# A change to a kernel

A Trainium2 kernel in raw Bass. Each change is traced through the code before it is run; then its result is given, and at the end why.

## The inputs

From the reference program:

~~~python
kernel_name = 'mk_conv_preact_d1_conv_nchw128_r4_928f8c'
_drawn_inputs = setup_inputs
def setup_inputs(seed: int=0):
    np.random.seed(seed)
    _w = jnp.asarray
    def _rec_inputs():
        import jax
        import jax.numpy as jnp
        _gk = jax.random.key(seed)
        x = -7.109e-05 + 0.9999 * jax.random.normal(jax.random.fold_in(_gk, 1), (8, 32, 64, 64), jnp.float32)
        return x
    x = _rec_inputs()
    def _L0_conv_setup():
        import jax, jax.numpy as jnp
        import numpy as np
        B, C, H, W = (8, 32, 64, 64)
        KERNELS = [1, 3, 5]
        def _dwconv(x, w, k):
            return jax.lax.conv_general_dilated(x, w, window_strides=(1, 1), padding=[(k // 2, k // 2), (k // 2, k // 2)], dimension_numbers=('NCHW', 'OIHW', 'NCHW'), feature_group_count=x.shape[1])
        key = jax.random.key(seed)
        ks = jax.random.split(key, 5)
        x = jax.random.normal(ks[0], (B, C, H, W), jnp.float32)
        w1 = jax.random.normal(ks[1], (4 * C, 1, 1, 1), jnp.float32) * 0.2
        w3 = jax.random.normal(ks[2], (4 * C, 1, 3, 3), jnp.float32) * 0.1
        w5 = jax.random.normal(ks[3], (4 * C, 1, 5, 5), jnp.float32) * 0.05
        w_proj = jax.random.normal(ks[4], (4 * C, 12 * C, 1, 1), jnp.float32) * 0.02
        return {'x': x, 'w1': w1, 'w3': w3, 'w5': w5, 'w_proj': w_proj}
    _L0_conv_all = _L0_conv_setup()
    _L0_conv_in = {k: v for k, v in _L0_conv_all.items() if k in ('w1', 'w3', 'w5', 'w_proj')}
    del _L0_conv_all
    return {'x': x, 'L0_conv_w1': _L0_conv_in['w1'], 'L0_conv_w3': _L0_conv_in['w3'], 'L0_conv_w5': _L0_conv_in['w5'], 'L0_conv_w_proj': _L0_conv_in['w_proj']}
def setup_inputs(seed=0):
    import zlib
    import numpy as np
    out = dict(_drawn_inputs(seed))
    spreads = {}
    factors = {}
    for name, (base, spread) in spreads.items():
        noise = np.random.default_rng([zlib.crc32(name.encode()), seed]).standard_normal(out[name].shape)
        drawn = base * np.exp(spread * noise) if base else spread * noise
        out[name] = jnp.asarray(drawn.astype(out[name].dtype))
    for name, factor in factors.items():
        out[name] = (out[name] * factor).astype(out[name].dtype)
    return out
~~~

## The kernel

This version passes the check below.

~~~python
from contextlib import ExitStack
import concourse.bass as bass
from concourse import mybir
ALU = mybir.AluOpType
ACT = mybir.ActivationFunctionType
F32 = mybir.dt.float32
F32R = mybir.dt.float32r
B, C, H, W = 8, 32, 64, 64
PH, PW = H // 2, W // 2
P = 4 * C
HALF = P // 2
PAIRS = B // 2
EPS = 1e-5
BANK_ROWS = 512 // PW
BANKS = PH // BANK_ROWS
PITCH = PW + 2
G_ROWS = PH + 4
G_SIZE = G_ROWS * PITCH + 4
S_SIZE = PH * PITCH + 4
INNER = [(0, -1), (0, 1)] + [(dy, dx) for dy in (-1, 1) for dx in (-1, 0, 1)] + [(0, 0)]
RING = [(dy, dx) for dy in range(-2, 3) for dx in range(-2, 3) if max(abs(dy), abs(dx)) == 2]
POOL_TAPS = [(0, 2), (-2, -2), (-2, 2), (2, -2), (2, 2), (-2, -1), (2, 1), (-1, -2)]
POOL_N = [6, 6, 6, 6, 7, 7, 7, 8]
POOL_OF = [POOL_TAPS[:n] for n in POOL_N]
DVE_FIRST = (0, -2)
DVE_OF = [[DVE_FIRST] + [t for t in RING if t not in POOL_OF[b] + [DVE_FIRST]]
          for b in range(B)]
N_INNER = len(INNER)
N_PROD = [len(taps) - 1 for taps in POOL_OF]
PROD_SIZE = max((PH - abs(dy)) * (PW - abs(dx)) for taps in POOL_OF for dy, dx in taps[1:])
LATE = tuple(range(8))
N_PADS = 7
PRODS = 10
TOP = BANK_ROWS + 1
WARM = (7, 2, 2, 9)
CHUNK = 3
CHUNKS = N_INNER // CHUNK
ACT_SCALED = 6
PARTS = 4
STATS = 12
COLS = 2 + PAIRS - 1
SUMS = 3
SLOTS = 4
HELD = 3
AREAS = 3
ADD_X_AT = {(b + AREAS, 0): b for b in range(B - AREAS)}
ADD_X_AT[(7, 4)] = 5
RING_AFTER_HIGH = {2: 0, 3: 1, 4: 2, 5: 3, 6: 4, 7: 6}
COMBINE_AT = {(0, 8): (1, 1, 2), (1, 0): (2, 2, PAIRS)}
RING_AFTER_WLO = {6: 5}
NEXT_IMAGE_AT = 3
INV_STD_AT = {(0, 2): (3, 2, 3), (1, 2): (4, 3, COLS)}
def products_before(b):
    return sum(N_PROD[:b])
def steps_before(b):
    return sum(len(DVE_OF[n]) - 1 for n in range(b))
def w5_col(tap):
    return (tap[0] + 2) * 5 + tap[1] + 2
W3_AT, W1_AT = 25, 34
N_COEF = 35
def w3_col(tap):
    return W3_AT + (tap[0] + 1) * 3 + tap[1] + 1
def span(d, lo, hi):
    return max(lo, -d), min(hi, PH - d)
def build(nc, x, w1, w3, w5, wp, out):
    with ExitStack() as ctx:
        def sb(name, shape, dt):
            return ctx.enter_context(nc.sbuf_tensor(name, shape, dt))
        def ps(name, shape):
            return ctx.enter_context(nc.psum_tensor(name, shape, F32))
        def sem(name):
            return ctx.enter_context(nc.semaphore(name))
        X = sb("X", [P, PAIRS, PH, W], F32)
        Y = sb("Y", [P, 2, PH, PW, 2], F32)
        G = sb("G", [P, SLOTS, G_SIZE], F32)
        HI = sb("HI", [P, SLOTS, S_SIZE], F32R)
        LO = sb("LO", [P, SLOTS, S_SIZE], F32R)
        RING_SUM = sb("RING_SUM", [P, SUMS, PH, PW], F32)
        PROD = sb("PROD", [P, PRODS, PROD_SIZE], F32)
        F = sb("F", [P, 2, PH * PW], F32)
        wp_sb = sb("wp_sb", [P, 3 * P], F32)
        w_sb = sb("w_sb", [P, N_COEF], F32)
        coef = sb("coef", [P, N_COEF], F32)
        wpT = sb("wpT", [P, 3, P], F32)
        weff = sb("weff", [P, N_INNER, P], F32)
        whi = sb("whi", [P, N_INNER, P], F32R)
        wlo = sb("wlo", [P, N_INNER, P], F32R)
        ident = sb("ident", [P, P], F32)
        ident_ph = sb("ident_ph", [P, P], F32)
        same = sb("same", [P, P], F32)
        mask = sb("mask", [P, PARTS], F32)
        XS = sb("XS", [P, 2, PH * PW], F32)
        stp = sb("stp", [P, 2, STATS], F32)
        spread = sb("spread", [P, 2, PARTS, STATS], F32)
        wp_ph = sb("wp_ph", [P, 3, P], F32)
        avg = sb("avg", [P, P], F32)
        mean = sb("mean", [P, PAIRS], F32)
        mhalf = sb("mhalf", [P, COLS], F32)
        st = sb("st", [P, PAIRS, 4, 6], F32)
        agg = sb("agg", [P, PAIRS, 2], F32)
        agg1 = sb("agg1", [P, 2, 2], F32)
        dev = sb("dev", [P, PAIRS], F32)
        dev2 = sb("dev2", [P, PAIRS], F32)
        vare = sb("vare", [P, COLS], F32)
        rstd = sb("rstd", [P, COLS], F32)
        nbias = sb("nbias", [P, COLS], F32)
        YP = ps("YP", [P, AREAS, PH * PW])
        ACC = ps("ACC", [P, PH, PW])
        WT_PS, SMALL = YP[:, 2, 0:512], YP[:, 2, 512:1024]
        COEF_PS = SMALL[:, 200:200 + N_COEF]
        SPREAD_PS = [YP[:, 1, 512 * n:512 * n + PARTS * STATS] for n in range(2)]
        COMB = [bank[:, 400:400 + 2 * PAIRS].rearrange("p (t s) -> p t s", s=2) for bank in (SMALL, SMALL, WT_PS, WT_PS)]
        x_loaded = [None] + [sem(f"x_loaded{t}") for t in range(1, PAIRS)]
        image_loaded = [sem(f"image_loaded{b}") for b in range(2)]
        xs_loaded = [sem(f"xs_loaded{n}") for n in range(3)]
        wp_loaded, w_loaded = sem("wp_loaded"), sem("w_loaded")
        coef_ready, coef_copied = sem("coef_ready"), sem("coef_copied")
        stat_const, part_stats, spread_done = sem("stat_const"), sem("part_stats"), sem("spread_done")
        spread_summed, agg1_done = sem("spread_summed"), sem("agg1_done")
        low_zero = sem("low_zero")
        const_step, pads_zero = sem("const_step"), sem("pads_zero")
        permuted, hi_top, hi_bottom = sem("permuted"), sem("hi_top"), sem("hi_bottom")
        wt_ready, wpT_ready = sem("wt_ready"), sem("wpT_ready")
        pool_scaled = sem("pool_scaled")
        w5_scaled, weff_step = sem("w5_scaled"), sem("weff_step")
        whi_ready, wlo_ready = sem("whi_ready"), sem("wlo_ready")
        bn_done, agg_done, comb_done = sem("bn_done"), sem("agg_done"), sem("comb_done")
        stat_step, rstd_done, stats_ready = sem("stat_step"), sem("rstd_done"), sem("stats_ready")
        mean_copied, dev_ready, dev2_ready = sem("mean_copied"), sem("dev_ready"), sem("dev2_ready")
        g_ready, hi_ready = sem("g_ready"), sem("hi_ready")
        neg_ready = sem("neg_ready")
        lo_ready = [sem(f"lo_ready{b}") for b in range(B)]
        first_prod, prod_ready, prod_added = sem("first_prod"), sem("prod_ready"), sem("prod_added")
        acc_step, late_done, f_ready = sem("acc_step"), sem("late_done"), sem("f_ready")
        last_bank = sem("last_bank")
        inner_done, conv_done, y_copied = sem("inner_done"), sem("conv_done"), sem("y_copied")
        half_added, last_added, stored = sem("half_added"), sem("last_added"), sem("stored")
        row_added = [sem(f"row_added{b}") for b in range(B - 2)]
        def image(tile, b, at, rows):
            size = rows * PITCH
            return tile[:, b % SLOTS, at:at + size].rearrange("p (r c) -> p r c", c=PITCH)
        def g_image(b, r0=0, r1=PH):
            return image(G, b, (2 + r0) * PITCH, r1 - r0)[:, :, 2:PITCH]
        def g_tap(b, tap, full=False):
            dy, dx = tap
            v = image(G, b, (2 + dy) * PITCH + 2 + dx, PH)[:, :, 0:PW]
            (r0, r1), (c0, c1) = ((0, PH), (0, PW)) if full else (span(dy, 0, PH), span(dx, 0, PW))
            return v[:, r0:r1, c0:c1]
        def part(tile, tap):
            (r0, r1), (c0, c1) = span(tap[0], 0, PH), span(tap[1], 0, PW)
            return tile[:, r0:r1, c0:c1]
        def prod(b, k):
            (r0, r1), (c0, c1) = span(POOL_OF[b][k + 1][0], 0, PH), span(POOL_OF[b][k + 1][1], 0, PW)
            return PROD[:, (products_before(b) + k) % PRODS, 0:(r1 - r0) * (c1 - c0)].rearrange("p (r c) -> p r c", c=c1 - c0)
        def s_image(tile, b, r0=0, r1=PH):
            return image(tile, b, r0 * PITCH, r1 - r0)[:, :, 2:PITCH]
        def of5(tap):
            return coef[:, w5_col(tap):w5_col(tap) + 1]
        block = ctx.enter_context(nc.Block())
        def col(b):
            return b if b < 2 else b // 2 + 1
        def load_image(eng, b, s):
            for i in range(2):
                p0 = HALF * (b % 2) + C * i
                src = x[b].rearrange("c (h i) w -> i c h w", i=2)[i]
                eng.dma_start(X[p0:p0 + C, b // 2, :, :], src).then_inc(s, 16)
        def load_parts(eng, b, c0, c1, s):
            src = x[b].rearrange("c (k r) w -> (c k) (r w)", k=PARTS)
            eng.dma_start(XS[:, b, c0:c1], src[:, c0:c1]).then_inc(s, 16)
        def store_rows(eng, b, i, r0, r1):
            p0 = HALF * (b % 2) + C * i
            dst = out[b].rearrange("c (h i) w -> i c h w", i=2)[i]
            eng.dma_start(dst[:, r0:r1, :], X[p0:p0 + C, b // 2, r0:r1, :]).then_inc(stored, 16)
        @block.sync
        def _(sp):
            load_parts(sp, 0, 0, 512, xs_loaded[0])
            load_parts(sp, 0, 512, 1024, xs_loaded[1])
            load_image(sp, 0, image_loaded[0])
            load_parts(sp, 1, 0, 1024, xs_loaded[2])
            load_image(sp, 1, image_loaded[1])
            for b in range(2, B):
                load_image(sp, b, x_loaded[b // 2])
            def store(b, r0, r1):
                for i in range(2):
                    store_rows(sp, b, i, r0, r1)
            for b in range(B - 2):
                sp.wait_ge(row_added[b], 16)
                store(b, 0, PH)
            for half in range(2):
                sp.wait_ge(half_added, half + 1)
                store(B - 2, half * BANK_ROWS, (half + 1) * BANK_ROWS)
            for half in range(2):
                sp.wait_ge(last_added, 2 * half + 2)
                store_rows(sp, B - 1, 0, half * BANK_ROWS, (half + 1) * BANK_ROWS)
            sp.wait_ge(stored, 16 * (2 * B + 4))
        @block.gpsimd
        def _(pool):
            pool.memset(ident[:, :], 0.0).then_inc(const_step, 1)
            pool.memset(avg[:, :], 0.0).then_inc(const_step, 1)
            pool.wait_ge(const_step, 2)
            pool.affine_select(out=ident[:, :], in_=ident[:, :], compare_op=ALU.not_equal, fill=1.0,
                               base=0, pattern=[[-1, P]], channel_multiplier=1).then_inc(const_step, 1)
            pool.affine_select(out=avg[:, :], in_=avg[:, :], compare_op=ALU.not_equal, fill=0.5,
                               base=0, pattern=[[-1, P]], channel_multiplier=1).then_inc(const_step, 1)
            pool.memset(same[:, :], 0.0).then_inc(stat_const, 1)
            for k in range(PARTS):
                pool.wait_ge(stat_const, k + 1)
                v = same[:, :].rearrange("p (n c) -> p n c", c=C)
                pool.affine_select(out=v, in_=v, compare_op=ALU.not_equal, fill=1.0, base=-k,
                                   pattern=[[0, P // C], [-PARTS, C]], channel_multiplier=1).then_inc(stat_const, 1)
            a = avg[:, :].rearrange("p (b i c) -> p b i c", b=2, i=2)
            for i in range(2):
                pool.wait_ge(const_step, 4 + i)
                pool.affine_select(out=a[:, :, i, :], in_=a[:, :, i, :], compare_op=ALU.not_equal, fill=0.5,
                                   base=-C * (1 - i), pattern=[[-HALF, 2], [-1, C]],
                                   channel_multiplier=1).then_inc(const_step, 1)
            pool.memset(mhalf[:, :], -0.5).then_inc(const_step, 1)
            def inv_std(n, a, b):
                pool.wait_ge(const_step, 7)
                pool.wait_ge(stat_step, n)
                pool.tensor_tensor(rstd[:, a:b], vare[:, a:b], mhalf[:, a:b], ALU.pow).then_inc(rstd_done, 1)
            def low_image(b):
                pool.wait_ge(hi_ready, b + 1)
                if b == 0:
                    pool.wait_ge(hi_top, 2)
                    pool.wait_ge(hi_bottom, 1)
                    pool.wait_ge(g_ready, 2)
                    pool.wait_ge(pads_zero, N_PADS)
                    pool.tensor_tensor(s_image(LO, b), g_image(b), s_image(HI, b).bitcast(F32),
                                       ALU.subtract).then_inc(lo_ready[0], 1)
                else:
                    pool.wait_ge(pads_zero, N_PADS)
                    pool.wait_ge(neg_ready, b)
                    at, size = 2 * PITCH + 2, PH * PITCH - 2
                    pool.dma_start(LO[:, b % SLOTS, 2:2 + size], G[:, b % SLOTS, at:at + size],
                                   accum_op=ALU.add).then_inc(lo_ready[b], 16)
            def sum_products(b):
                pool.wait_ge(first_prod, b + 1)
                for k in range(N_PROD[b]):
                    if k == NEXT_IMAGE_AT and b + 1 < B:
                        low_image(b + 1)
                    pool.wait_ge(prod_ready, products_before(b) + k + 1)
                    if k > 0:
                        pool.wait_ge(prod_added, products_before(b) + k)
                    dst = part(RING_SUM[:, b % SUMS, :, :], POOL_OF[b][k + 1])
                    pool.tensor_tensor(dst, dst, prod(b, k), ALU.add).then_inc(prod_added, 1)
                    if (b, k) in ADD_X_AT:
                        add_x(ADD_X_AT[b, k])
                    if (b, k) in INV_STD_AT:
                        inv_std(*INV_STD_AT[b, k])
            def add_x(b):
                p0, t = HALF * (b % 2), b // 2
                pool.wait_ge(y_copied, 2 * (b + 1))
                pool.dma_start(X[p0:p0 + HALF, t, :, :].rearrange("p h w -> p (h w)"),
                               Y[p0:p0 + HALF, t % 2, :, :, :].rearrange("p h w j -> p (h w j)"),
                               accum_op=ALU.add).then_inc(row_added[b], 16)
            inv_std(1, 0, 1)
            pool.wait_ge(wpT_ready, 1)
            pool.wait_ge(coef_copied, 1)
            for n in range(ACT_SCALED, N_INNER):
                pool.tensor_scalar(weff[:, n, :], wpT[:, 2, :], of5(INNER[n]), None, ALU.mult).then_inc(pool_scaled, 1)
            pool.wait_ge(whi_ready, CHUNKS)
            for k in range(CHUNKS):
                taps = slice(k * CHUNK, (k + 1) * CHUNK)
                pool.tensor_tensor(wlo[:, taps, :], weff[:, taps, :],
                                   whi[:, taps, :].bitcast(F32), ALU.subtract).then_inc(wlo_ready, 1)
                if k == 0:
                    pool.wait_ge(part_stats, 5)
                    pool.tensor_tensor(spread[:, 1, :, :], stp[:, 1, None, :].to_broadcast([P, PARTS, STATS]),
                                       mask[:, :, None].to_broadcast([P, PARTS, STATS]), ALU.mult).then_inc(spread_done, 1)
            low_image(0)
            inv_std(2, 1, 2)
            for b in range(B):
                sum_products(b)
            pool.wait_ge(y_copied, 2 * (B - 1))
            for half in range(2):
                rows = slice(half * BANK_ROWS, (half + 1) * BANK_ROWS)
                xr = X[0:HALF, PAIRS - 1, rows, :].rearrange("p h w -> p (h w)")
                yr = Y[0:HALF, (PAIRS - 1) % 2, rows, :, :].rearrange("p h w j -> p (h w j)")
                pool.tensor_tensor(xr, xr, yr, ALU.add).then_inc(half_added, 1)
        @block.scalar
        def _(act):
            act.dma_start(wp_sb[:, :], wp.rearrange("o c a b -> o (c a b)")).then_inc(wp_loaded, 16)
            act.dma_start(w_sb[:, 0:W3_AT], w5.rearrange("c a h w -> c (a h w)")).then_inc(w_loaded, 16)
            act.dma_start(w_sb[:, W3_AT:W1_AT], w3.rearrange("c a h w -> c (a h w)")).then_inc(w_loaded, 16)
            act.dma_start(w_sb[:, W1_AT:N_COEF], w1.rearrange("c a h w -> c (a h w)")).then_inc(w_loaded, 16)
            def copy_wpT(k):
                act.activation(wpT[:, k, :].rearrange("p (j i o) -> p j i o", j=2, i=2),
                               WT_PS[:, k * P:(k + 1) * P].rearrange("p (i j o) -> p j i o", j=2, i=2),
                               ACT.Copy).then_inc(wpT_ready, 1)
            act.wait_ge(wt_ready, 1)
            copy_wpT(2)
            act.wait_ge(coef_ready, 1)
            act.activation(coef[:, :], COEF_PS, ACT.Copy).then_inc(coef_copied, 1)
            copy_wpT(1)
            act.wait_ge(wpT_ready, 1)
            act.wait_ge(coef_copied, 1)
            def scale_w5(n0, n1):
                for n in range(n0, n1):
                    act.activation(weff[:, n, :], wpT[:, 2, :], ACT.Copy,
                                   scale=of5(INNER[n])).then_inc(w5_scaled, 1)
            scale_w5(0, CHUNK)
            def high_half(r0, r1, j, done):
                src = X[0:HALF, 0, r0:r1, :].rearrange("p h (w j) -> p h w j", j=2)[:, :, :, j]
                act.activation(s_image(HI, 0, r0, r1)[HALF * j:HALF * (j + 1)], src, ACT.Identity,
                               bias=nbias[0:HALF, 0:1], scale=rstd[0:HALF, 0:1]).then_inc(done, 1)
            def normalise(b, r0, r1, done):
                if b >= SLOTS:
                    act.wait_ge(f_ready, b - SLOTS + 1)
                    act.wait_ge(lo_ready[b - SLOTS], 16 if b > SLOTS else 1)
                t, p0 = b // 2, HALF * (b % 2)
                rows = X[p0:p0 + HALF, t, r0:r1, :].rearrange("p h (w j) -> p h w j", j=2)
                for j in range(2):
                    act.activation(g_image(b, r0, r1)[HALF * j:HALF * (j + 1)], rows[:, :, :, j], ACT.Identity,
                                   bias=nbias[p0:p0 + HALF, col(b):col(b) + 1],
                                   scale=rstd[p0:p0 + HALF, col(b):col(b) + 1]).then_inc(done, 1)
            def split(b):
                act.wait_ge(g_ready, 2 * b + 2)
                if b >= SLOTS:
                    act.wait_ge(inner_done, b - SLOTS + 1)
                act.activation(s_image(HI, b), g_image(b), ACT.Copy).then_inc(hi_ready, 1)
                act.wait_ge(hi_ready, b + 1)
                act.activation(s_image(LO, b), s_image(HI, b).bitcast(F32), ACT.Copy,
                               scale=-1.0).then_inc(neg_ready, 1)
            def copy_y(b):
                act.wait_ge(conv_done, b + 1)
                if b >= 4:
                    act.wait_ge(row_added[b - 4], 16)
                p0 = HALF * (b % 2)
                for j in range(2):
                    act.activation(Y[p0:p0 + HALF, b // 2 % 2, :, :, j],
                                   YP[HALF * j:HALF * (j + 1), b % AREAS, :].rearrange("p (h w) -> p h w", w=PW),
                                   ACT.Copy).then_inc(y_copied, 1)
            def products(b):
                if b - SUMS in LATE:
                    act.wait_ge(f_ready, b - SUMS + 1)
                elif b > SUMS:
                    act.wait_ge(acc_step, steps_before(b - SUMS) + 1)
                act.activation(RING_SUM[:, b % SUMS, :, :], g_tap(b, POOL_OF[b][0], True), ACT.Copy,
                               scale=of5(POOL_OF[b][0])).then_inc(first_prod, 1)
                for k in range(N_PROD[b]):
                    if k == NEXT_IMAGE_AT and b + 1 < B:
                        prepare(b + 1)
                    if products_before(b) + k >= PRODS:
                        act.wait_ge(prod_added, products_before(b) + k - PRODS + 1)
                    act.activation(prod(b, k), g_tap(b, POOL_OF[b][k + 1]), ACT.Copy,
                                   scale=of5(POOL_OF[b][k + 1])).then_inc(prod_ready, 1)
            def prepare(b):
                if b in (1, 2, 4):
                    act.wait_ge(stats_ready, {1: 2, 2: 3, 4: COLS}[b])
                if b == 1:
                    act.wait_ge(image_loaded[1], 32)
                normalise(b, 0, PH, g_ready)
                split(b)
            act.wait_ge(pads_zero, N_PADS)
            act.wait_ge(image_loaded[0], 32)
            act.wait_ge(stats_ready, 1)
            high_half(0, TOP, 0, hi_top)
            scale_w5(CHUNK, ACT_SCALED)
            copy_wpT(0)
            high_half(TOP, PH, 0, hi_bottom)
            high_half(TOP, PH, 1, hi_ready)
            normalise(0, 0, PH, g_ready)
            act.wait_ge(g_ready, 2)
            for b in range(B):
                if b >= AREAS:
                    copy_y(b - AREAS)
                products(b)
            copy_y(B - 3)
            copy_y(B - 2)
            for half in range(2):
                act.wait_ge(last_added, 2 * half + 2)
                store_rows(act, B - 1, 1, half * BANK_ROWS, (half + 1) * BANK_ROWS)
        @block.vector
        def _(dve):
            def permute(dst, src):
                dve.tensor_copy(dst.rearrange("p (j i c) -> p j i c", j=2, i=2),
                                src.rearrange("p (i j c) -> p j i c", i=2, j=2)).then_inc(permuted, 1)
            dve.memset(LO[:, SLOTS - 1, :].bitcast(F32), 0.0).then_inc(low_zero, 1)
            for tile, n in ((HI, SLOTS), (LO, SLOTS - 1)):
                v = tile[:, 0:n, 0:PH * PITCH].rearrange("p b (r c) -> p b r c", c=PITCH)
                dve.memset(v[:, :, :, 0:2].bitcast(F32), 0.0).then_inc(pads_zero, 1)
                dve.memset(tile[:, 0:n, PH * PITCH:S_SIZE].bitcast(F32), 0.0).then_inc(pads_zero, 1)
            v = G[:, :, 0:G_ROWS * PITCH].rearrange("p b (r c) -> p b r c", c=PITCH)
            dve.memset(v[:, :, 2:PH + 2, 0:2], 0.0).then_inc(pads_zero, 1)
            dve.memset(G[:, :, 0:2 * PITCH], 0.0).then_inc(pads_zero, 1)
            dve.memset(G[:, :, (PH + 2) * PITCH:G_SIZE], 0.0).then_inc(pads_zero, 1)
            dve.wait_ge(const_step, 3)
            permute(ident_ph[:, :], ident[:, :])
            dve.tensor_reduce(mask[:, :], ident[:, :].rearrange("p (c k) -> p k c", k=PARTS), mybir.AxisListType.X,
                              ALU.add).then_inc(part_stats, 1)
            def bn(t):
                dve.wait_ge(x_loaded[t], 64)
                for q in range(4):
                    rows = X[:, t, q * PH // 4:(q + 1) * PH // 4, :].rearrange("p h w -> p (h w)")
                    dve.bn_stats(st[:, t, q, :], rows).then_inc(bn_done, 1)
            def part_bn(b, n):
                if b == 0 or n == 0:
                    dve.wait_ge(xs_loaded[n + 2 * b], 16)
                dve.bn_stats(stp[:, b, 6 * n:6 * n + 6], XS[:, b, 512 * n:512 * (n + 1)]).then_inc(part_stats, 1)
            def part_variance(b):
                dve.wait_ge(spread_summed, b + 1)
                dve.bn_aggr(agg1[:, b, :], SPREAD_PS[b]).then_inc(agg1_done, 1)
                dve.wait_ge(agg1_done, b + 1)
                dve.tensor_scalar(vare[:, b:b + 1], agg1[:, b, 1:2], EPS, None, ALU.add).then_inc(stat_step, 1)
            def part_bias(b):
                dve.wait_ge(rstd_done, b + 1)
                dve.tensor_scalar(nbias[:, b:b + 1], agg1[:, b, 0:1], rstd[:, b:b + 1], -1.0,
                                  ALU.mult, ALU.mult).then_inc(stats_ready, 1)
            def aggregate(t):
                dve.wait_ge(bn_done, 4 * t)
                dve.bn_aggr(agg[:, t, :], st[:, t, :, :].rearrange("p q s -> p (q s)")).then_inc(agg_done, 1)
            def variance(n, a, b):
                dve.wait_ge(comb_done, n)
                dve.tensor_copy(mean[:, a:b], COMB[a][:, a:b, 0]).then_inc(mean_copied, 1)
                dve.tensor_tensor(dev[:, a:b], agg[:, a:b, 0], COMB[a][:, a:b, 0], ALU.subtract).then_inc(dev_ready, 1)
                dve.wait_ge(dev_ready, n)
                for t in range(a, b):
                    dve.tensor_scalar(dev2[:, t:t + 1], dev[:, t:t + 1], dev[:, t:t + 1], EPS,
                                      ALU.mult, ALU.add).then_inc(dev2_ready, 1)
                dve.wait_ge(dev2_ready, b - 1)
                dve.tensor_tensor(vare[:, a + 1:b + 1], dev2[:, a:b], COMB[a][:, a:b, 1], ALU.add).then_inc(stat_step, 1)
            def bias(n, a, b):
                dve.wait_ge(rstd_done, n + 2)
                dve.wait_ge(mean_copied, n)
                for t in range(a, b):
                    dve.tensor_scalar(nbias[:, t + 1:t + 2], mean[:, t:t + 1], rstd[:, t + 1:t + 2], -1.0,
                                      ALU.mult, ALU.mult).then_inc(stats_ready, 1)
            def add_w3(*taps):
                for n in taps:
                    if n < ACT_SCALED:
                        dve.wait_ge(w5_scaled, n + 1)
                    else:
                        dve.wait_ge(pool_scaled, n - ACT_SCALED + 1)
                    dve.scalar_tensor_tensor(weff[:, n, :], wpT[:, 1, :], coef[:, w3_col(INNER[n]):w3_col(INNER[n]) + 1],
                                             weff[:, n, :], ALU.mult, ALU.add).then_inc(weff_step, 1)
            def cast_w(k):
                taps = slice(k * CHUNK, (k + 1) * CHUNK)
                dve.wait_ge(weff_step, (k + 1) * CHUNK + (k == CHUNKS - 1))
                dve.tensor_copy(whi[:, taps, :], weff[:, taps, :]).then_inc(whi_ready, 1)
            dve.wait_ge(wp_loaded, 16)
            for k in range(3):
                permute(wp_ph[:, k, :], wp_sb[:, k * P:(k + 1) * P])
            part_bn(0, 0)
            part_bn(0, 1)
            dve.wait_ge(part_stats, 3)
            dve.tensor_tensor(spread[:, 0, :, :], stp[:, 0, None, :].to_broadcast([P, PARTS, STATS]),
                              mask[:, :, None].to_broadcast([P, PARTS, STATS]), ALU.mult).then_inc(spread_done, 1)
            part_variance(0)
            dve.wait_ge(wpT_ready, 2)
            dve.wait_ge(coef_copied, 1)
            add_w3(0, 1, 2)
            part_bias(0)
            cast_w(0)
            dve.wait_ge(stats_ready, 1)
            dve.wait_ge(image_loaded[0], 32)
            dve.wait_ge(pads_zero, N_PADS)
            dve.tensor_scalar(s_image(HI, 0, 0, TOP)[HALF:P],
                              X[0:HALF, 0, 0:TOP, :].rearrange("p h (w j) -> p h w j", j=2)[:, :, :, 1],
                              rstd[0:HALF, 0:1], nbias[0:HALF, 0:1], ALU.mult, ALU.add).then_inc(hi_top, 1)
            add_w3(3, 4, 5)
            cast_w(1)
            add_w3(6, 7, 8)
            dve.wait_ge(weff_step, N_INNER)
            dve.wait_ge(wpT_ready, 3)
            dve.scalar_tensor_tensor(weff[:, N_INNER - 1, :], wpT[:, 0, :], coef[:, W1_AT:W1_AT + 1],
                                     weff[:, N_INNER - 1, :], ALU.mult, ALU.add).then_inc(weff_step, 1)
            cast_w(2)
            part_bn(1, 0)
            part_bn(1, 1)
            def add_tap(b, k):
                tap, last = DVE_OF[b][k], len(DVE_OF[b]) - 1
                steps, f_image = steps_before(b), F[:, b % 2, :].rearrange("p (h w) -> p h w", w=PW)
                if k > 0:
                    dve.wait_ge(acc_step, steps + k)
                if k == 0 and b in LATE:
                    if b > 0:
                        dve.wait_ge(f_ready, b)
                    dve.wait_ge(g_ready, 2 * b + 2)
                    dve.tensor_scalar(ACC[:, :, :], g_tap(b, tap, True), of5(tap), None,
                                      ALU.mult).then_inc(acc_step, 1)
                elif k == 0:
                    dve.wait_ge(f_ready, b)
                    dve.wait_ge(prod_added, products_before(b + 1))
                    dve.scalar_tensor_tensor(ACC[:, :, :], g_tap(b, tap, True), of5(tap), RING_SUM[:, b % SUMS, :, :],
                                             ALU.mult, ALU.add).then_inc(acc_step, 1)
                elif k < last:
                    dve.scalar_tensor_tensor(part(ACC, tap), g_tap(b, tap), of5(tap), part(ACC, tap),
                                             ALU.mult, ALU.add).then_inc(acc_step, 1)
                elif b in LATE:
                    dve.scalar_tensor_tensor(part(ACC, tap), g_tap(b, tap), of5(tap), part(ACC, tap),
                                             ALU.mult, ALU.add).then_inc(late_done, 1)
                    dve.wait_ge(late_done, LATE.index(b) + 1)
                    if b >= 2:
                        dve.wait_ge(conv_done, b - 1)
                    dve.wait_ge(prod_added, products_before(b + 1))
                    dve.tensor_tensor(f_image, ACC[:, :, :], RING_SUM[:, b % SUMS, :, :], ALU.add).then_inc(f_ready, 1)
                else:
                    if b >= 2:
                        dve.wait_ge(conv_done, b - 1)
                    dve.scalar_tensor_tensor(f_image, g_tap(b, tap, True), of5(tap), ACC[:, :, :],
                                             ALU.mult, ALU.add).then_inc(f_ready, 1)
            between = {(0, 1): lambda: part_variance(1), (0, 2): lambda: part_bias(1), (0, 3): lambda: (bn(1), aggregate(1)),
                       (0, 4): lambda: (variance(1, 1, 2), bn(2), aggregate(2)), (0, 5): lambda: bias(1, 1, 2),
                       (0, 6): lambda: (bn(3), aggregate(3)), (0, 7): lambda: variance(2, 2, PAIRS),
                       (0, 9): lambda: bias(2, 2, PAIRS)}
            for b in range(B):
                for k in range(len(DVE_OF[b])):
                    add_tap(b, k)
                    if (b, k) in between:
                        between[b, k]()
            for half in range(2):
                dve.wait_ge(last_bank, half + 1)
                r0 = half * BANK_ROWS
                for j in range(2):
                    xr = X[HALF:P, PAIRS - 1, r0:r0 + BANK_ROWS, :].rearrange("p h (w j) -> p h w j", j=2)[:, :, :, j]
                    yr = YP[HALF * j:HALF * (j + 1), (B - 1) % AREAS, r0 * PW:(r0 + BANK_ROWS) * PW].rearrange("p (h w) -> p h w", w=PW)
                    dve.tensor_tensor(xr, yr, xr, ALU.add).then_inc(last_added, 1)
        @block.tensor
        def _(pe):
            def keep_warm(tile, n):
                nc.tensor.matmul(YP[:, 0, 0:n], tile, tile, start=True, stop=True)
            pe.wait_ge(const_step, 3)
            for _ in range(WARM[0]):
                keep_warm(ident[:, :], P)
            for k in range(3):
                pe.wait_ge(permuted, k + 2)
                mm = nc.tensor.transpose(WT_PS[:, k * P:(k + 1) * P], wp_ph[:, k, :], ident[:, :])
            mm.then_inc(wt_ready, 1)
            def sum_parts(b):
                pe.wait_ge(spread_done, b + 1)
                if b == 0:
                    pe.wait_ge(stat_const, PARTS + 1)
                nc.tensor.matmul(SPREAD_PS[b], same[:, :], spread[:, b, :, :].rearrange("p k s -> p (k s)"),
                                 start=True, stop=True).then_inc(spread_summed, 1)
            def combine(n, a, b):
                pe.wait_ge(const_step, 6)
                pe.wait_ge(agg_done, b - 1)
                nc.tensor.matmul(COMB[a][:, a:b, :].rearrange("p t s -> p (t s)"), avg[:, :],
                                 agg[:, a:b, :].rearrange("p t s -> p (t s)"),
                                 start=True, stop=True).then_inc(comb_done, 1)
            def tap_matmuls(b, n, w, tile, start=False, banks=range(BANKS)):
                dy, dx = INNER[n]
                c0, c1 = (0, PW) if abs(dx) < 2 else span(dx, 0, PW)
                for bank in banks:
                    r0, r1 = span(dy, bank * BANK_ROWS, (bank + 1) * BANK_ROWS)
                    src = image(tile, b, (r0 + dy) * PITCH + 2 + dx, r1 - r0)[:, :, c0:c1]
                    dst = YP[:, b % AREAS, r0 * PW:r1 * PW].rearrange("p (r c) -> p r c", c=PW)[:, :, c0:c1]
                    mm = nc.tensor.matmul(dst, w[:, n, :], src, start=start, stop=False, skip_group_check=True)
                return mm
            def high(b):
                if b == 0:
                    pe.wait_ge(hi_top, 2)
                    for bank, k in ((0, 0), (0, 1), (1, 0), (1, 1), (0, 2), (1, 2)):
                        pe.wait_ge(whi_ready, k + 1)
                        if bank == 1 and k == 0:
                            pe.wait_ge(hi_bottom, 1)
                            pe.wait_ge(hi_ready, 1)
                        for n in range(k * CHUNK, (k + 1) * CHUNK):
                            tap_matmuls(b, n, whi, HI, start=(n == 0), banks=[bank])
                else:
                    pe.wait_ge(hi_ready, b + 1)
                    if b == 2:
                        pe.wait_ge(stat_step, 4)
                    if b >= AREAS:
                        pe.wait_ge(y_copied, 2 * (b - AREAS + 1))
                    for n in range(N_INNER):
                        tap_matmuls(b, n, whi, HI, start=(n == 0))
                if b in RING_AFTER_HIGH:
                    ring(RING_AFTER_HIGH[b])
                for n in range(N_INNER):
                    if b == 0 and n % CHUNK == 0:
                        pe.wait_ge(wlo_ready, n // CHUNK + 1)
                        if n == CHUNK:
                            sum_parts(1)
                    tap_matmuls(b, n, wlo, HI)
                if b in RING_AFTER_WLO:
                    ring(RING_AFTER_WLO[b])
            def low(b):
                pe.wait_ge(lo_ready[b], 16 if b > 0 else 1)
                held = HELD if b == B - 1 else 0
                for n in range(N_INNER):
                    mm = tap_matmuls(b, n, whi, LO, banks=range(BANKS) if n < N_INNER - held else [0])
                    if (b, n) in COMBINE_AT:
                        combine(*COMBINE_AT[b, n])
                mm.then_inc(inner_done, 1)
            def ring(b):
                pe.wait_ge(f_ready, b + 1)
                for bank in range(BANKS):
                    if b == B - 1 and bank == 1:
                        for n in range(N_INNER - HELD, N_INNER):
                            tap_matmuls(b, n, whi, LO, banks=[1])
                    cols = slice(bank * 512, (bank + 1) * 512)
                    mm = nc.tensor.matmul(YP[:, b % AREAS, cols], wpT[:, 2, :], F[:, b % 2, cols],
                                          start=False, stop=True, skip_group_check=True)
                    if b == B - 1:
                        mm.then_inc(last_bank, 1)
                if b < B - 1:
                    mm.then_inc(conv_done, 1)
            for _ in range(WARM[1]):
                keep_warm(ident[:, :], P)
            sum_parts(0)
            for _ in range(WARM[2]):
                keep_warm(ident[:, :], P)
            pe.wait_ge(w_loaded, 48)
            nc.tensor.matmul(COEF_PS, ident_ph[:, :], w_sb[:, :], start=True, stop=True).then_inc(coef_ready, 1)
            pe.wait_ge(low_zero, 1)
            zeros = LO[:, SLOTS - 1, :]
            for _ in range(WARM[3]):
                nc.tensor.matmul(YP[:, 0, 0:512], zeros[:, 0:P], zeros[:, 0:512], start=True, stop=True)
            for b in range(B):
                high(b)
                low(b)
            ring(B - 1)
_INS = ["x", "L0_conv_w1", "L0_conv_w3", "L0_conv_w5", "L0_conv_w_proj"]
def kernel(**inputs):
    import numpy as _np
    import concourse.bacc as _bacc
    from concourse import mybir as _mybir
    from concourse.bass_utils import run_bass_kernel_spmd as _run
    nc = _bacc.Bacc("TRN2", target_bir_lowering=False, num_devices=1)
    arrays, args = {}, []
    for name in _INS:
        a = _np.ascontiguousarray(inputs[name])
        arrays[f"in_{name}_dram"] = a
        args.append(nc.dram_tensor(f"in_{name}_dram", a.shape, _mybir.dt.from_np(a.dtype), kind="ExternalInput").ap())
    args.append(nc.dram_tensor("out_dram", (B, C, H, W), F32, kind="ExternalOutput").ap())
    build(nc, *args)
    r = _run(nc, [arrays], core_ids=[0])
    return r.results[0]["out_dram"]
~~~

## The check

Each version is built for the chip and then run in the instruction-level simulator with its race detector on. The run must end, and the outputs must be finite and agree with the reference within bounds. A version can fail by a data race, a semaphore race, a deadlock, NaN or inf, wrong values, a read of memory that it has not written, or a refusal by the build. The simulator fills memory that was never written with NaN and refuses most reads of bytes that still belong to an earlier tile.

## Change 1, to the kernel above

~~~diff
--- before.py
+++ after.py
@@ -32,7 +32,7 @@
 N_PADS = 7
 PRODS = 10
 TOP = BANK_ROWS + 1
-WARM = (7, 2, 2, 9)
+WARM = (7, 4, 1, 10)
 CHUNK = 3
 CHUNKS = N_INNER // CHUNK
 ACT_SCALED = 6
@@ -46,10 +46,10 @@
 ADD_X_AT = {(b + AREAS, 0): b for b in range(B - AREAS)}
 ADD_X_AT[(7, 4)] = 5
 RING_AFTER_HIGH = {2: 0, 3: 1, 4: 2, 5: 3, 6: 4, 7: 6}
-COMBINE_AT = {(0, 8): (1, 1, 2), (1, 0): (2, 2, PAIRS)}
+COMBINE_AT = {(0, 8): (1, 1, 2), (1, 1): (2, 2, PAIRS)}
 RING_AFTER_WLO = {6: 5}
 NEXT_IMAGE_AT = 3
-INV_STD_AT = {(0, 2): (3, 2, 3), (1, 2): (4, 3, COLS)}
+INV_STD_AT = {(0, 3): (3, 2, 3), (1, 2): (4, 3, COLS)}
 def products_before(b):
     return sum(N_PROD[:b])
 def steps_before(b):
@@ -119,6 +119,7 @@
         spread_summed, agg1_done = sem("spread_summed"), sem("agg1_done")
         low_zero = sem("low_zero")
         const_step, pads_zero = sem("const_step"), sem("pads_zero")
+        ident_permuted = sem("ident_permuted")
         permuted, hi_top, hi_bottom = sem("permuted"), sem("hi_top"), sem("hi_bottom")
         wt_ready, wpT_ready = sem("wt_ready"), sem("wpT_ready")
         pool_scaled = sem("pool_scaled")
@@ -254,20 +255,17 @@
                 pool.dma_start(X[p0:p0 + HALF, t, :, :].rearrange("p h w -> p (h w)"),
                                Y[p0:p0 + HALF, t % 2, :, :, :].rearrange("p h w j -> p (h w j)"),
                                accum_op=ALU.add).then_inc(row_added[b], 16)
-            inv_std(1, 0, 1)
             pool.wait_ge(wpT_ready, 1)
             pool.wait_ge(coef_copied, 1)
             for n in range(ACT_SCALED, N_INNER):
+                if n == ACT_SCALED + 1:
+                    inv_std(1, 0, 1)
                 pool.tensor_scalar(weff[:, n, :], wpT[:, 2, :], of5(INNER[n]), None, ALU.mult).then_inc(pool_scaled, 1)
-            pool.wait_ge(whi_ready, CHUNKS)
             for k in range(CHUNKS):
+                pool.wait_ge(whi_ready, min(k + 2, CHUNKS))
                 taps = slice(k * CHUNK, (k + 1) * CHUNK)
                 pool.tensor_tensor(wlo[:, taps, :], weff[:, taps, :],
                                    whi[:, taps, :].bitcast(F32), ALU.subtract).then_inc(wlo_ready, 1)
-                if k == 0:
-                    pool.wait_ge(part_stats, 5)
-                    pool.tensor_tensor(spread[:, 1, :, :], stp[:, 1, None, :].to_broadcast([P, PARTS, STATS]),
-                                       mask[:, :, None].to_broadcast([P, PARTS, STATS]), ALU.mult).then_inc(spread_done, 1)
             low_image(0)
             inv_std(2, 1, 2)
             for b in range(B):
@@ -288,18 +286,24 @@
                 act.activation(wpT[:, k, :].rearrange("p (j i o) -> p j i o", j=2, i=2),
                                WT_PS[:, k * P:(k + 1) * P].rearrange("p (i j o) -> p j i o", j=2, i=2),
                                ACT.Copy).then_inc(wpT_ready, 1)
+            act.wait_ge(wp_loaded, 16)
+            for k in (2, 1, 0):
+                act.activation(wp_ph[:, k, :].rearrange("p (j i c) -> p j i c", j=2, i=2),
+                               wp_sb[:, k * P:(k + 1) * P].rearrange("p (i j c) -> p j i c", i=2, j=2),
+                               ACT.Copy).then_inc(permuted, 1)
             act.wait_ge(wt_ready, 1)
             copy_wpT(2)
+            act.wait_ge(wt_ready, 2)
+            copy_wpT(1)
             act.wait_ge(coef_ready, 1)
             act.activation(coef[:, :], COEF_PS, ACT.Copy).then_inc(coef_copied, 1)
-            copy_wpT(1)
             act.wait_ge(wpT_ready, 1)
             act.wait_ge(coef_copied, 1)
             def scale_w5(n0, n1):
                 for n in range(n0, n1):
                     act.activation(weff[:, n, :], wpT[:, 2, :], ACT.Copy,
                                    scale=of5(INNER[n])).then_inc(w5_scaled, 1)
-            scale_w5(0, CHUNK)
+            scale_w5(0, ACT_SCALED)
             def high_half(r0, r1, j, done):
                 src = X[0:HALF, 0, r0:r1, :].rearrange("p h (w j) -> p h w j", j=2)[:, :, :, j]
                 act.activation(s_image(HI, 0, r0, r1)[HALF * j:HALF * (j + 1)], src, ACT.Identity,
@@ -356,10 +360,10 @@
             act.wait_ge(image_loaded[0], 32)
             act.wait_ge(stats_ready, 1)
             high_half(0, TOP, 0, hi_top)
-            scale_w5(CHUNK, ACT_SCALED)
-            copy_wpT(0)
             high_half(TOP, PH, 0, hi_bottom)
             high_half(TOP, PH, 1, hi_ready)
+            act.wait_ge(wt_ready, 3)
+            copy_wpT(0)
             normalise(0, 0, PH, g_ready)
             act.wait_ge(g_ready, 2)
             for b in range(B):
@@ -373,9 +377,6 @@
                 store_rows(act, B - 1, 1, half * BANK_ROWS, (half + 1) * BANK_ROWS)
         @block.vector
         def _(dve):
-            def permute(dst, src):
-                dve.tensor_copy(dst.rearrange("p (j i c) -> p j i c", j=2, i=2),
-                                src.rearrange("p (i j c) -> p j i c", i=2, j=2)).then_inc(permuted, 1)
             dve.memset(LO[:, SLOTS - 1, :].bitcast(F32), 0.0).then_inc(low_zero, 1)
             for tile, n in ((HI, SLOTS), (LO, SLOTS - 1)):
                 v = tile[:, 0:n, 0:PH * PITCH].rearrange("p b (r c) -> p b r c", c=PITCH)
@@ -386,7 +387,8 @@
             dve.memset(G[:, :, 0:2 * PITCH], 0.0).then_inc(pads_zero, 1)
             dve.memset(G[:, :, (PH + 2) * PITCH:G_SIZE], 0.0).then_inc(pads_zero, 1)
             dve.wait_ge(const_step, 3)
-            permute(ident_ph[:, :], ident[:, :])
+            dve.tensor_copy(ident_ph[:, :].rearrange("p (j i c) -> p j i c", j=2, i=2),
+                            ident[:, :].rearrange("p (i j c) -> p j i c", i=2, j=2)).then_inc(ident_permuted, 1)
             dve.tensor_reduce(mask[:, :], ident[:, :].rearrange("p (c k) -> p k c", k=PARTS), mybir.AxisListType.X,
                               ALU.add).then_inc(part_stats, 1)
             def bn(t):
@@ -438,18 +440,18 @@
                 taps = slice(k * CHUNK, (k + 1) * CHUNK)
                 dve.wait_ge(weff_step, (k + 1) * CHUNK + (k == CHUNKS - 1))
                 dve.tensor_copy(whi[:, taps, :], weff[:, taps, :]).then_inc(whi_ready, 1)
-            dve.wait_ge(wp_loaded, 16)
-            for k in range(3):
-                permute(wp_ph[:, k, :], wp_sb[:, k * P:(k + 1) * P])
+            def spread_parts(b):
+                dve.wait_ge(part_stats, 3 + 2 * b)
+                dve.tensor_tensor(spread[:, b, :, :], stp[:, b, None, :].to_broadcast([P, PARTS, STATS]),
+                                  mask[:, :, None].to_broadcast([P, PARTS, STATS]), ALU.mult).then_inc(spread_done, 1)
             part_bn(0, 0)
             part_bn(0, 1)
-            dve.wait_ge(part_stats, 3)
-            dve.tensor_tensor(spread[:, 0, :, :], stp[:, 0, None, :].to_broadcast([P, PARTS, STATS]),
-                              mask[:, :, None].to_broadcast([P, PARTS, STATS]), ALU.mult).then_inc(spread_done, 1)
-            part_variance(0)
+            spread_parts(0)
             dve.wait_ge(wpT_ready, 2)
             dve.wait_ge(coef_copied, 1)
-            add_w3(0, 1, 2)
+            add_w3(0)
+            part_variance(0)
+            add_w3(1, 2)
             part_bias(0)
             cast_w(0)
             dve.wait_ge(stats_ready, 1)
@@ -468,6 +470,7 @@
             cast_w(2)
             part_bn(1, 0)
             part_bn(1, 1)
+            spread_parts(1)
             def add_tap(b, k):
                 tap, last = DVE_OF[b][k], len(DVE_OF[b]) - 1
                 steps, f_image = steps_before(b), F[:, b % 2, :].rearrange("p (h w) -> p h w", w=PW)
@@ -500,10 +503,10 @@
                         dve.wait_ge(conv_done, b - 1)
                     dve.scalar_tensor_tensor(f_image, g_tap(b, tap, True), of5(tap), ACC[:, :, :],
                                              ALU.mult, ALU.add).then_inc(f_ready, 1)
-            between = {(0, 1): lambda: part_variance(1), (0, 2): lambda: part_bias(1), (0, 3): lambda: (bn(1), aggregate(1)),
-                       (0, 4): lambda: (variance(1, 1, 2), bn(2), aggregate(2)), (0, 5): lambda: bias(1, 1, 2),
-                       (0, 6): lambda: (bn(3), aggregate(3)), (0, 7): lambda: variance(2, 2, PAIRS),
-                       (0, 9): lambda: bias(2, 2, PAIRS)}
+            between = {(0, 0): lambda: part_variance(1), (0, 2): lambda: part_bias(1), (0, 3): lambda: (bn(1), aggregate(1)),
+                       (0, 5): lambda: (variance(1, 1, 2), bn(2), aggregate(2)), (0, 6): lambda: bias(1, 1, 2),
+                       (0, 8): lambda: (bn(3), aggregate(3)), (1, 0): lambda: variance(2, 2, PAIRS),
+                       (1, 2): lambda: bias(2, 2, PAIRS)}
             for b in range(B):
                 for k in range(len(DVE_OF[b])):
                     add_tap(b, k)
@@ -523,10 +526,12 @@
             pe.wait_ge(const_step, 3)
             for _ in range(WARM[0]):
                 keep_warm(ident[:, :], P)
-            for k in range(3):
-                pe.wait_ge(permuted, k + 2)
-                mm = nc.tensor.transpose(WT_PS[:, k * P:(k + 1) * P], wp_ph[:, k, :], ident[:, :])
-            mm.then_inc(wt_ready, 1)
+            for n, k in enumerate((2, 1, 0)):
+                pe.wait_ge(permuted, n + 1)
+                nc.tensor.transpose(WT_PS[:, k * P:(k + 1) * P], wp_ph[:, k, :], ident[:, :]).then_inc(wt_ready, 1)
+            pe.wait_ge(ident_permuted, 1)
+            pe.wait_ge(w_loaded, 48)
+            nc.tensor.matmul(COEF_PS, ident_ph[:, :], w_sb[:, :], start=True, stop=True).then_inc(coef_ready, 1)
             def sum_parts(b):
                 pe.wait_ge(spread_done, b + 1)
                 if b == 0:
@@ -570,9 +575,9 @@
                     ring(RING_AFTER_HIGH[b])
                 for n in range(N_INNER):
                     if b == 0 and n % CHUNK == 0:
+                        if n == 0:
+                            sum_parts(1)
                         pe.wait_ge(wlo_ready, n // CHUNK + 1)
-                        if n == CHUNK:
-                            sum_parts(1)
                     tap_matmuls(b, n, wlo, HI)
                 if b in RING_AFTER_WLO:
                     ring(RING_AFTER_WLO[b])
@@ -602,8 +607,6 @@
             sum_parts(0)
             for _ in range(WARM[2]):
                 keep_warm(ident[:, :], P)
-            pe.wait_ge(w_loaded, 48)
-            nc.tensor.matmul(COEF_PS, ident_ph[:, :], w_sb[:, :], start=True, stop=True).then_inc(coef_ready, 1)
             pe.wait_ge(low_zero, 1)
             zeros = LO[:, SLOTS - 1, :]
             for _ in range(WARM[3]):
~~~

### Trace

1. The diff, in order.
- `WARM` becomes (7, 4, 1, 10): the warm-up matmuls write YP bank 0.
- `COMBINE_AT` moves combine 2 to (1,1), and `INV_STD_AT` moves inv_std 3 to (0,3).
- `ident_permuted` is a new semaphore.
- Pool: `inv_std(1,0,1)` moves inside the scaling loop. The wlo loop waits for `min(k + 2, CHUNKS)`. The spread[1] product leaves Pool.
- ACT: three permuting copies fill wp_ph and increment `permuted`. `copy_wpT` 2 and 1 wait for wt_ready 1 and 2. The six w5 scalings run together. `copy_wpT(0)` moves later, behind wt_ready 3.
- DVE: ident_ph increments `ident_permuted`, `spread_parts` handles both spreads, part_variance(0) follows add_w3(0), and the `between` table moves.
- PE: transposes run in the order 2, 1, 0 and each increments wt_ready. The coef matmul moves up, and sum_parts(1) precedes the first wlo chunk.

2. Warm-ups. Bank 0 receives only start=True matmuls from PE before high(0), also on PE, opens its group with start=(n == 0). The zeros operand keeps its `low_zero` wait. Closed.

3. A new writer of wp_ph and a new semaphore for ident_ph. ACT reads wp_sb after `act.wait_ge(wp_loaded, 16)`. It writes k=2, 1, 0 with permuted 1, 2, 3, and PE waits for n+1 in the same order. ident_ph is written by DVE after const_step 3, and PE waits for ident_permuted 1 and w_loaded 48 before the coef matmul. Each semaphore has one incrementing engine. Both permuting views keep the former index order, so the values match.

4. Statistics of images 0 and 1. part_stats counts mask 1, image 0 at 2 and 3, image 1 at 4 and 5; `3 + 2 * b` gives 3 and 5. spread_done reaches 1 and 2, both from DVE. sum_parts(1) needs 2, which comes before add_tap(0,0), and part_variance(1) follows that tap. PE can reach sum_parts(1) because whi_ready 3 comes from cast_w(2), ahead of spread_parts(1). Could inv_std(1) hang inside the loop? It needs stat_step 1, which needs spread_summed 1 and add_w3(0); the latter needs only w5_scaled 1 from ACT. No Pool result past it is required. Closed.

5. Weights. ACT finishes w5_scaled 6 without needing stats. DVE taps 0 to 5 wait for 1 to 6, and taps 6 to 8 for pool_scaled 1 to 3. weff_step values 3, 6 and 10 gate the casts. Pool chunk k=0 waits for whi_ready 2, k=1 for 3, k=2 for 3; each covers whi[k]. PE waits for wlo_ready 1, 2, 3. DVE needs wpT_ready 3 for w1. ACT reaches copy_wpT(0) after stats_ready 1, image_loaded and its high halves, none of which needs w1. Its wt_ready 3 wait closes the write-before-read of that slice.

6. Later statistics.
- DVE_OF[0] has 16 - 6 = 10 taps, k=0..9, so (0,8) exists. aggregate(1) runs at (0,3), giving agg_done 1 for combine 1 at PE (0,8). variance(1) at (0,5) raises stat_step to 3.
- Pool at (0,3) first does low_image(1), which needs stats_ready 2 from DVE (0,2). It then performs inv_std 3, giving rstd_done 3 for bias at DVE (0,6).
- aggregate(3) at (0,8) gives agg_done 3. PE (1,1) combines, and DVE (1,0) sees comb_done 2 and gives stat_step 4. Pool (1,2) gives rstd_done 4 for bias at DVE (1,2).
- ACT products(1) reaches k=2 before prepare(2), and its stats_ready 3 was already met. High(2) waits for stat_step 4 after low(1). There is no cycle, and stats_ready totals 2+1+2 = COLS = 5.

7. The split wt_ready. WT_PS is `YP[:, 2, 0:512]`. An area has 1024 fp32, so this is the single bank 4, and slices k=2, 1, 0 occupy columns 256:384, 128:256 and 0:128 of it. Before, only the last transpose incremented:
`mm.then_inc(wt_ready, 1)`
so ACT could not read until all three had written. Now each carries `.then_inc(wt_ready, 1)`, and ACT does
`act.wait_ge(wt_ready, 1)` then `copy_wpT(2)`.
Is transpose k=1 or k=0 ordered against that read? PE waits only for permuted 2 and 3, and both increments precede copy_wpT(2) in the ACT stream. PE waits for nothing that copy_wpT(2) completes. In the other direction ACT has waited for value 1 alone, which proves only transpose k=2. The byte columns are disjoint, but bank and quadrants are the same: 128 partitions, bank 4. The Trainium skill's PSUM page says a TensorE write and a ScalarE read of one bank and quadrant at once raise a collision even at disjoint columns, and asks for guarding by bank and quadrant.

8. Likelihood of real overlap. ACT runs permute 2, permute 1, permute 0. Transpose k=2 can run during permute 1, and transpose k=1 during permute 0. Permute 0 completing raises permuted to 3 and releases transpose k=0. ACT then finds wt_ready already at least 1 and starts copy_wpT(2) from bank 4. Both engines enter the same bank at about the same moment. copy_wpT(1), after value 2, is likewise unordered with transpose k=0.

9. Other banks. SPREAD_PS[0] is in bank 2 and SPREAD_PS[1] in bank 3; high(1) follows hi_ready 2, which follows part_bias(1). COEF_PS is in bank 5, apart from the bank 4 copies. Combine 1 writes bank 5 after the coef copy, through the weight chain. Combine 2 writes bank 4 after copy_wpT(0), because hi_ready 2 comes later in the ACT stream. The tail keeps `last_bank` per bank. No further conflict appears.

10. Forecast. Semaphore totals, values and the wait graph hold. The certain weakness is the unordered pair in bank 4: transposes k=1 and k=0 against copy_wpT(2), where the former single increment kept PE and ACT apart. A bank-level race check would report it early, before any output. Only a check going by bytes alone would let it through, since the columns do not overlap.

Verdict before the run: it fails with a data race (chance of passing: 30 in 100).

### Result

The version failed with a data race.

~~~text
PsumBankConflict: PSUM bank conflict (core 0): Activation READ(YP) and the earlier PE WRITE(YP) both use PSUM bank 4, partitions 0-31, and nothing orders them: the earlier instruction is PE instruction #10 and engine Activation is only synchronized with PE instructions through #8.
Prior Instruction I-878 :  PE Matmult wait:S[permuted]>=3 out=[dt.float32@YP_set+2048:[[3072, 128], [1, 128]]] in=[dt.float32@ident_set:[[128, 128], [1, 128]], dt.float32@wp_ph_set:[[384, 128], [1, 128]]] start_tensor_calc=True stop_tensor_calc=True is_transpose=True tile_size=(128, 128) tile_position=(0, 0)  update:S[wt_ready]++1
Current Instruction I-355 : ACT Activation wait:S[wt_ready]>=1 out=[dt.float32@wpT_set+256:[[384, 128], [1, 128]]] in=[dt.float32@YP_set+2304:[[3072, 128], [32, 2], [64, 2], [1, 32]], 0, 1, 0] func=ActivationFunctionType.Copy  update:S[wpT_ready]++1
~~~

## Trying a fix

Step 7 found this fault. PE instruction #10, waiting for `permuted` 3, is transpose k=0 into bank 4. The Activation read at byte 2304 is `copy_wpT(2)`, released by `wt_ready` 1 and synchronized only through PE #8, transpose k=2. It needs all three transposes finished.

~~~diff
--- before.py
+++ after.py
@@ -292,5 +292,5 @@
                                wp_sb[:, k * P:(k + 1) * P].rearrange("p (i j c) -> p j i c", i=2, j=2),
                                ACT.Copy).then_inc(permuted, 1)
-            act.wait_ge(wt_ready, 1)
+            act.wait_ge(wt_ready, 3)
             copy_wpT(2)
             act.wait_ge(wt_ready, 2)
~~~

With `wt_ready` 3, every transpose has left bank 4 before any of the three copies starts, so `copy_wpT(1)` is covered too. From ACT the three increments need only `permuted` 3, raised earlier in the ACT stream, so no cycle arises. The later waits for 2 and 3 stay satisfied. `COEF_PS` lies in bank 5, and combine 2 follows `copy_wpT(0)` through `hi_ready` 2. The residual risk is a second fault in the moved statistics, hidden by this early stop. Chance of passing: 92 in 100.

The patched version passed the check.

The pass confirms that three finished transposes before the copies suffice; the patched version was not run on a chip. It cures the fault, but gives up overlap of `copy_wpT(2)` with transposes k=1 and k=0, and makes the waits for 2 and 3 redundant. Slices in separate banks could keep it. In the cause, "read at byte 2304" is false: `YP_set+2304` counts fp32 elements, so it is byte 9216.

## Why change 1 failed

The deciding rule is exclusion by bank × quadrant rather than by bytes; it is stated in the message and in the Trainium skill's PSUM page. In the passing kernel, `mm.then_inc(wt_ready, 1)` after the last transpose alone released ACT, so all three transposes into the bank had finished.

By that page an actual overlap on a chip raises `PSUM_COLLISION` and mostly corrupts the read; how often it would occur here is not run.

The trace in hindsight. The forecast was right, by the true cause. Steps 7 and 8 decided it and hold.

Step 4 is false in "the latter needs only w5_scaled 1 from ACT": DVE also passes `dve.wait_ge(wpT_ready, 2)` and `dve.wait_ge(coef_copied, 1)` first; both precede w5_scaled 1 on ACT, so its finding stands.

Step 6 is unsupported in "its stats_ready 3 was already met": value 3 comes from DVE after tap (0,6), and nothing orders that before ACT's k=2. The wait can block but closes no cycle; the patched version's pass agrees.

The result settles step 10's doubt whether the check goes by bank.

To carry over. When one completion increment after several PSUM writes is split into one per write, check whether the slices share a bank and quadrant. A reader released by the first increment must still be ordered with every later write by another engine to that bank in the quadrants it reads, even at disjoint columns.
